# A change to a kernel

A Trainium2 kernel in raw Bass for eight cores. Each change is traced through the code before it is run; then its result is given, and at the end why.

## The inputs

The reference program's inputs, by name, type and shape, before any split over the cores:

~~~text
L0_attn_x: float32 [4, 1024, 128]
L0_attn_Wq: float32 [128, 128]
L0_attn_Wk: float32 [128, 128]
L0_attn_Wv: float32 [128, 128]
L0_attn_Wo: float32 [128, 128]
L0_attn_bo: float32 [128]
L0_attn_rel_emb: float32 [17]
L0_ffn_W_in: float32 [128, 128]
L0_ffn_b_in: float32 [128]
L0_ffn_W_gate: float32 [128, 8]
L0_ffn_b_gate: float32 [8]
L0_ffn_W1: float32 [8, 128, 512]
L0_ffn_b1: float32 [8, 512]
L0_ffn_W2: float32 [8, 512, 128]
L0_ffn_b2: float32 [8, 128]
L0_ffn_W_out: float32 [128, 128]
L0_ffn_b_out: float32 [128]
~~~

## The kernel

This version passes the check below. Parts that the changes do not touch are left out, as marked.

~~~python
from contextlib import ExitStack
from itertools import chain as one_after_another
import concourse.bass as bass
from concourse import mybir
F32 = mybir.dt.float32
BF16 = mybir.dt.bfloat16
I32 = mybir.dt.int32
ALU = mybir.AluOpType
ACT = mybir.ActivationFunctionType
AXX = mybir.AxisListType.X
P = 128
CORES = 8
BATCH = 4
SEQ = 1024
TILES = SEQ // P
QS = TILES // 2
CHUNK = 512
TPC = CHUNK // P
EXPERTS = 8
HID = 512
HT = HID // P
PIECES = 4
EPP = EXPERTS // PIECES
LOW_ROWS = 32
PAIR = LOW_ROWS + EXPERTS
HEADS = 16
HD = 8
CLIP = 16
GROUPS = HEADS // 4
BAND = P + CLIP
# ... lines 31 to 34 left out
LOWEST = -3e38
SCALE = float(HD) ** -0.5
def columns(*widths):
    at, out = 0, {}
    for name, n in widths:
        out[name] = slice(at, at + n)
# ... lines 41 to 49 stand in the diff
    c = np.zeros((P, K1_ALL), np.float32)
    p = np.arange(P)
# ... lines 52 to 59 left out
    c[:, K1["klo0"]] = (klo + (MASKED if padded else 0.0) * (r == 26))[:, None]
    c[:, K1["kbias"]] = 1.0 * ((r >= 24) & (r <= 26))[:, None]
# ... lines 62 to 69 stand in the diff
    with ctx:
        def sb(name, shape, dt=F32):
            return ctx.enter_context(nc.sbuf_tensor(name, shape, dt))
        def sem(name):
            return ctx.enter_context(nc.semaphore(name))
        PS = ctx.enter_context(nc.psum_tensor("PS", [P, 8, CHUNK], F32))
        bank = [PS[:, i, :] for i in range(8)]
        X = sb("X", [P, TILES, P])
# ... lines 78 to 84 stand in the diff
        weights = sb("weights", [P, 4, W_PART], BF16)
        w1_hi, w1_lo = (weights[:, k, :].rearrange("p (e h) -> p e h", e=EXPERTS) for k in (0, 1))
# ... lines 87 to 97 stand in the diff
        t_hi, t_lo = sb("t_hi", [P, SEQ], BF16), sb("t_lo", [P, SEQ], BF16)
        xnT, h32 = sb("xnT", [P, 2, CHUNK]), sb("h32", [P, 2, CHUNK])
        shared = sb("shared", [P, (EXPERTS + HT) * CHUNK])
        shared_at = [0]
        def part_of_shared(*shape):
# ... lines 103 to 105 left out
            first = shared_at[0]
            shared_at[0] += n
# ... lines 108 to 118 stand in the diff
        top1, top2, rt1, rt2 = (sb(n, [P, TILES]) for n in ("top1", "top2", "rt1", "rt2"))
# ... lines 120 to 131 left out
        RING = 4
        shared_at[0] = 0
        T, TD = part_of_shared(RING, 4, BAND), part_of_shared(RING, 4, P)
# ... lines 135 to 143 left out
        s_x = [sem(f"x_loaded{c}") for c in range(2)]
        s_k1, s_p1, s_p2 = sem("constants_loaded"), sem("first_parameters_loaded"), sem("parameters_loaded")
# ... lines 146 to 165 stand in the diff
            "k_first", "k_second", "v_full", "v_ready", "nmax_ready", "m_chain", "m4_ready", "nm_ready", "mt_full", "mt_done", "td_ready", "s_full",
            "exp_done", "pv_done", "cs_ready", "den_full", "rec_ready", "rexp_ready", "rb_full", "ctxn_ready",
            "o_full", "x_added")}
        b_full = [sem(f"attn_b_full{u}") for u in range(2)]
        b_free = [sem(f"attn_b_free{u}") for u in range(2)]
# ... lines 171 to 178 left out
        def advance(steps, n):
            for _ in range(n):
                next(steps, None)
# ... lines 182 to 184 left out
        reader = {3: None, 4: None, 5: None, 6: None, 7: None}
        def wait_bank(pe, b):
            if reader[b] is not None:
                pe.wait_ge(*reader[b])
        def dve_layer_norm(dve, t0, tiles, xn_ready):
            ts = slice(t0, t0 + tiles)
            for t in range(t0, t0 + tiles):
                ins = dve.bn_stats(bn[:, t, :], X[:, t, :])
            yield from gap(dve, ins)
            for t in range(t0, t0 + tiles):
                ins = dve.bn_aggr(mv[:, t, :], bn[:, t, :])
            yield from gap(dve, ins)
            yield from gap(dve, dve.tensor_scalar(var_eps[:, ts], mv[:, ts, 1], LN_EPS, None, ALU.add))
            yield from gap(dve, dve.tensor_scalar(rstd[:].bitcast(I32)[:, ts], var_eps[:].bitcast(I32)[:, ts], -0.5, ROOT_GUESS,
                                        ALU.mult, ALU.add))
            for _ in range(NEWTON_STEPS):
                yield from gap(dve, dve.scalar_tensor_tensor(out=newton[:, ts], in0=rstd[:, ts], scalar=-0.5, in1=rstd[:, ts],
                                                   op0=ALU.mult, op1=ALU.mult))
                yield from gap(dve, dve.tensor_tensor(newton[:, ts], newton[:, ts], var_eps[:, ts], ALU.mult))
                yield from gap(dve, dve.scalar_tensor_tensor(out=rstd[:, ts], in0=newton[:, ts], scalar=1.5, in1=rstd[:, ts],
                                                   op0=ALU.add, op1=ALU.mult))
            for t in range(t0, t0 + tiles):
                dve.tensor_scalar(xn[:, t, :], X[:, t, :], mv[:, t, 0:1], rstd[:, t:t + 1],
                                  ALU.subtract, ALU.mult).then_inc(xn_ready, 1)
                yield
# ... lines 210 to 216 left out
        PIECE = EPP * HID
        NEXT_PIECE = (0, 1, 4)
        def piece(k):
            return slice(k * PIECE, (k + 1) * PIECE)
# ... lines 221 to 235 stand in the diff
            return slice(t0, t0 + tiles)
        def tokens_of(n, c):
            t0, tiles = CHUNKS[n][c]
            return slice(P * t0, P * (t0 + tiles))
        def width_of(n, c):
# ... lines 241 to 251 stand in the diff
            start = width_of(n, c) * (q % UNIT_BUFFERS[n])
# ... lines 253 to 261 left out
            pe_transpose_tiles(pe, b, t0, tiles, F[n]["xn_ready"], normed(n, c) - tiles, F[n]["tr_full"])
# ... lines 263 to 270 left out
        def pe_ffn_gate(pe, n, c):
# ... lines 272 to 274 left out
            for k in range(CHUNKS[n][c][1]):
                ins = pe.matmul(bank[b][:, EXPERTS * k:EXPERTS * (k + 1)], h32[:, c, P * k:P * (k + 1)],
                                w_gate, start=(k == 0), stop=True, skip_group_check=True)
            ins.then_inc(F[n]["lg_full"], 1)
            reader[b] = (F[n]["lg_ready"], c + 1)
        def ffn_pe(pe, n):
            f, CH = F[n], len(CHUNKS[n])
# ... lines 282 to 288 stand in the diff
                    ins = pe.matmul(bank[7][0:PAIR, P * k:P * (k + 1)], route_pair[:, t0 + k, :], ident_bf[:],
# ... lines 290 to 362 stand in the diff
                            attn_pe_project(pe, 2 * (e - 5))
                    if e:
# ... lines 365 to 387 stand in the diff
                        attn_pe_project(pe, 2 * (e - 5) + 1)
            down(CH - 1, EXPERTS - 1)
# ... lines 390 to 396 stand in the diff
                           ACT.Identity).then_inc(F[n]["xnT_ready"], 1)
        def act_ffn_hidden_hi(act, n, c):
            act.wait_ge(F[n]["h32_ready"], c + 1)
            act.activation(t_hi[:, tokens_of(n, c)], h32[:, c, 0:width_of(n, c)],
                           ACT.Identity).then_inc(F[n]["hi_ready"], 1)
        def act_route_exp(act, n, c):
            ts = tiles_of(n, c)
            act.wait_ge(F[n]["rt_d"], c + 1)
            act.activation(rt2[:, ts], rt1[:, ts], ACT.Exp).then_inc(F[n]["rt_e"], 1)
        def ffn_act(act, n):
            f, CH = F[n], len(CHUNKS[n])
            def route_copy(c):
# ... lines 409 to 425 stand in the diff
                act.activation(neg_bf[:], neg, ACT.Identity).then_inc(s_bf, 1)
                act.wait_ge(s_p1, 16)
# ... lines 428 to 448 stand in the diff
                        act_ffn_hidden_hi(act, n, 1)
# ... lines 450 to 454 left out
                    if q >= 2:
                        act.wait_ge(f["dn_full"], q - 1)
                    width = width_of(n, c)
                    for k, (first, last, hi_by, _) in enumerate(PARTS[n]):
                        if q >= UNIT_BUFFERS[n]:
                            wait_part(act, n, "lo", q - UNIT_BUFFERS[n], k)
                        for ht in range(first, last):
# ... lines 462 to 473 stand in the diff
                        act_route_exp(act, 1, 0)
# ... lines 475 to 494 left out
        def dve_ffn_gate(dve, n, c):
            tiles = CHUNKS[n][c][1]
            dve.wait_ge(F[n]["lg_full"], c + 1)
            dve.tensor_tensor(logits[:, tiles_of(n, c), :],
                              bank[INPUT_BANKS[n, c][2]][:, 0:tiles * EXPERTS].rearrange("p (t e) -> p t e", t=tiles),
                              b_gate.unsqueeze(1).to_broadcast([P, tiles, EXPERTS]),
                              ALU.add).then_inc(F[n]["lg_ready"], 1)
            dve.wait_ge(F[n]["lg_ready"], c + 1)
        def largest(dve, bc, ordb, src, oh, top, tmp):
            yield from gap(dve, dve.tensor_reduce(top, src, AXX, ALU.max))
            yield from gap(dve, dve.tensor_tensor(oh, src, top.unsqueeze(2).to_broadcast(bc), ALU.is_ge))
            yield from gap(dve, dve.tensor_tensor(oh, oh, ordb, ALU.mult))
# ... lines 507 to 513 stand in the diff
            ordb = order.unsqueeze(1).to_broadcast(bc)
# ... lines 515 to 520 left out
            dve.tensor_tensor(r1, t2, t1, ALU.subtract).then_inc(F[n]["rt_d"], 1)
# ... lines 522 to 534 left out
        def ffn_dve(dve, n):
            f, CH = F[n], len(CHUNKS[n])
            def parts(c, e, between, n_between):
# ... lines 538 to 541 left out
                for k, (first, last, hi_by, lo_by) in enumerate(PARTS[n]):
                    hi, lo = mid_hi[:, s, first:last, 0:width], mid_lo[:, s, first:last, 0:width]
                    units = units_of(n, c, q, first, last)
                    if hi_by == "dve":
                        dve.wait_ge(f["mid32_ready"], q * HT + last)
                        dve.tensor_copy(hi, units).then_inc(f["hi_dve"], 1)
                        advance(between, n_between)
                    if lo_by == "dve":
# ... lines 550 to 591 stand in the diff
                for e in range(EXPERTS):
# ... lines 593 to 615 stand in the diff
                        if (c, e) == (0, 7):
                            dve_ffn_gate(dve, 2, 1)
                            small = route_weights(dve, 2, 1)
                        if (c, e) in ((0, 7), (1, 0)):
# ... lines 620 to 628 stand in the diff
                        dve_event(dve, "OD", LAST_BLOCK)
                    if (n, c, e) == (2, 0, 5):
# ... lines 631 to 675 stand in the diff
                    first, last, width = *PARTS[n][0][0:2], width_of(n, c)
                    wait_part(pool, n, "hi", q, 0)
                    if q >= 2:
# ... lines 679 to 704 stand in the diff
                                                  ALU.subtract))
            yield from gap(dve, dve.memset(A[:], 0.0))
            for dist in range(CLIP):
                yield from gap(dve, dve.scalar_tensor_tensor(out=A[:], in0=shift[:, 144 + dist:144 + dist + BAND],
                                                             scalar=rel_diff[:, dist:dist + 1], in1=A[:],
                                                             op0=ALU.mult, op1=ALU.add))
            yield from gap(dve, dve.tensor_copy(D[:], A[:, 0:CLIP]))
            yield from gap(dve, dve.tensor_scalar(A[:], A[:], rel[:, CLIP:CLIP + 1], None, ALU.add))
            dve.tensor_scalar(msk[:], neg, 0.0, None, ALU.is_lt)
            yield from gap(dve, dve.tensor_scalar(m2[:], A[:, CLIP:], -1.0, 1.0, ALU.mult, ALU.add))
            yield from gap(dve, dve.tensor_tensor(m2[:], m2[:], msk[:], ALU.mult))
            yield from gap(dve, dve.tensor_tensor(A[:, CLIP:], A[:, CLIP:], m2[:], ALU.add))
            dve.tensor_copy(A0[:, CLIP:], A[:, CLIP:])
            yield from gap(dve, dve.tensor_scalar(keep[:], c1[:, K1["pad"]], -1.0, 1.0, ALU.mult, ALU.add))
# ... lines 719 to 730 stand in the diff
            return w[:, i, :, :].rearrange("p g c -> p (g c)")
        def act_attention_weights(act, step):
            if step == 0:
                act.wait_ge(s_p2, 16)
                act.activation(sq_far[:], rel[:, CLIP:CLIP + 1], ACT.Identity, scale=SCALE).then_inc(s_scale, 1)
# ... lines 736 to 745 left out
        def pool_attention_weights(pool, step):
            if step == 0:
                pool.wait_ge(s_ahi, 1)
            if step < 3:
                pool.tensor_tensor(wa_flat(wa_lo, step), attention_weight(step), wa_flat(wa_hi, step), ALU.subtract)
            else:
                pool.tensor_tensor(wv_lo[:], wv, wv_hi[:], ALU.subtract).then_inc(s_aw, 1)
        FAR, NEAR, KEY_EVEN, KEY_ODD = range(4)
        PROJ = []
# ... lines 755 to 760 left out
        KEYS = [i for i, (what, _) in enumerate(PROJ) if what in (KEY_EVEN, KEY_ODD)]
# ... lines 762 to 767 left out
            pe_transpose_tiles(pe, b, TPC * chunk, TPC, a["xn_ready"], TPC * chunk, a["tr_full"])
# ... lines 769 to 803 left out
        def attn_dve_project(dve, i):
# ... lines 805 to 817 left out
            dve.scalar_tensor_tensor(out=keys_full(i)[:, lo:], in0=hi[:, lo:], scalar=c1[:, K1["klo"]],
                                     in1=src[:, lo:], op0=ALU.mult, op1=ALU.add).then_inc(a["pr_done"], 1)
        def key_place(i, j):
            what, g = PROJ[i]
# ... lines 822 to 829 stand in the diff
                ins = pool.tensor_tensor(key_place(i, j), keys_full(i).rearrange("p (s k) -> p s k", k=P),
                                         head.unsqueeze(2).to_broadcast([P, QS, P]), ALU.mult)
            if last == 4:
                ins.then_inc(a["k_ready"], 1)
        def attn_act_keys(act, i):
            act.wait_ge(a["pr_done"], i + 1)
            for j in range(4):
                head = c1[:, K1["head"].start + j:K1["head"].start + j + 1]
                ins = act.activation(key_place(i, j), keys_full(i).rearrange("p (s k) -> p s k", k=P), ACT.Identity,
# ... lines 839 to 846 stand in the diff
                ins = dve.tensor_scalar(key_place(i, j), keys_full(i).rearrange("p (s k) -> p s k", k=P),
# ... lines 848 to 867 left out
        STAGES = [(g, s) for slots in ((1, 0), (3, 2)) for pair in range(GROUPS // 2)
                  for g in (2 * pair, 2 * pair + 1) for s in slots]
        LAST_BLOCK = len(STAGES) // QS - 1
# ... lines 871 to 884 left out
        ROUTE_ROUNDS = 4
# ... lines 886 to 1206 left out
        def attention_act(act):
# ... lines 1208 to 1214 left out
            attn_act_keys(act, EVEN + 1)
# ... lines 1216 to 1222 stand in the diff
            attn_dve_input(dve, 1)
# ... lines 1224 to 1235 left out
        def _(sp):
# ... lines 1237 to 1243 left out
            sp.dma_start(c1[:], k1).then_inc(s_k1, 16)
            sp.dma_start(par1[:], p1).then_inc(s_p1, 16)
# ... lines 1246 to 1248 left out
            sp.dma_start(par2[:], p2).then_inc(s_p2, 16)
# ... lines 1250 to 1256 stand in the diff
        @block.gpsimd
# ... lines 1258 to 1282 left out
def kernel(**inputs):
# ... lines 1284 to 1286 left out
    def given(name):
        return np.asarray(inputs["L0_" + name])
    def rows(v):
        return np.repeat(v.reshape(1, -1), P, axis=0)
    def heads_three_times(w):
        v = np.zeros((P, HEADS, 32), np.float32)
# ... lines 1293 to 1311 stand in the diff
    for core in range(CORES):
        b, odd = divmod(core, 2)
        tiles = [max(t - 1 + odd, 0) for t in stored]
# ... lines 1315 to 1322 left out
    for core in range(CORES):
# ... lines 1324 to 1326 left out
~~~

## The check

Each version is built for the chip and then run in the instruction-level simulator with its race detector on. The run must end, and the outputs must be finite and agree with the reference within bounds. A version can fail by a data race, a semaphore race, a deadlock, NaN or inf, wrong values, a read of memory that it has not written, or a refusal by the build. The simulator fills memory that was never written with NaN and refuses most reads of bytes that still belong to an earlier tile. The race detector takes semaphore waits and drains, with what follows from them, as order. Queue order serves between TensorE's matmuls and transposes, except in the row-tile case below; on another engine it does not order a compute instruction's write after an earlier compute instruction's read, whatever the distance. It also counts as data races, when nothing orders them, two engines on one PSUM bank and 32-partition quadrant, reads included; two matmuls from different row tiles of one tiling mode into one bank and quadrant; and two Pool instructions in which different Q7 cores both read or both write the same 16 partitions, the cores being counted from each operand's start partition. A wait on an engine's compute instruction covers its earlier compute instructions. Most reads of SBUF or PSUM bytes last written under another tensor's name are refused, padding included.

## Change 1, to the kernel above

~~~diff
--- before.py
+++ after.py
@@ -41,9 +41,10 @@
         at += n
     return out, at
 K1, K1_ALL = columns(("ident", P), ("shift", 320), ("neg", P), ("qlo", 1), ("klo", 1), ("klo0", 1), ("qbias", 1),
-                     ("kbias", 1), ("pad", 1), ("order", EXPERTS), ("sel", EXPERTS), ("head", 4))
-P1, P1_ALL = columns(("w_in", P), ("w_gate", EXPERTS), ("b_in", 1), ("b_gate", EXPERTS), ("b1", EXPERTS * HT))
-P2, P2_ALL = columns(("b2", P), ("w_out", P), ("b_out", P), ("bo", P), ("rel", CLIP + 1), ("wv", P),
+                     ("kbias", 1), ("pad", 1), ("order", EXPERTS), ("head", 4))
+P1, P1_ALL = columns(("w_in", P), ("w_gate", EXPERTS), ("b_in", 1), ("b_gate", EXPERTS), ("b1", EXPERTS * HT),
+                     ("w_out", P), ("b2t", PAIR), ("b_out", P))
+P2, P2_ALL = columns(("bo", P), ("rel", CLIP + 1), ("wv", P),
                      ("wq", GROUPS * P), ("wk", GROUPS * P), ("wo", GROUPS * P))
 def consts(padded):
     import numpy as np
@@ -62,8 +63,6 @@
     c[:, K1["pad"]] = 1.0 if padded else 0.0
     c[:, K1["order"]] = EXPERTS - np.arange(EXPERTS)
     c[p, K1["head"].start + p // 32] = 1.0
-    for e in range(EXPERTS):
-        c[e, K1["sel"].start + e] = c[LOW_ROWS + e, K1["sel"].start + e] = 1.0
     return c
 def build(nc, x, k1, p1, p2, w1, w2, out):
     ctx = ExitStack()
@@ -78,7 +77,8 @@
         c1, par1, par2 = sb("c1", [P, K1_ALL]), sb("par1", [P, P1_ALL]), sb("par2", [P, P2_ALL])
         ident, shift, neg, order = (c1[:, K1[n]] for n in ("ident", "shift", "neg", "order"))
         w_in, w_gate, b_in, b_gate, b1 = (par1[:, P1[n]] for n in ("w_in", "w_gate", "b_in", "b_gate", "b1"))
-        b2, w_out, b_out, bo, rel, wv = (par2[:, P2[n]] for n in ("b2", "w_out", "b_out", "bo", "rel", "wv"))
+        w_out, b2t, b_out = (par1[:, P1[n]] for n in ("w_out", "b2t", "b_out"))
+        bo, rel, wv = (par2[:, P2[n]] for n in ("bo", "rel", "wv"))
         wq, wk = par2[:, P2["wq"]], par2[:, P2["wk"]]
         wo = par2[:, P2["wo"]].rearrange("p (g n) -> p g n", g=GROUPS)
         W_PART = EXPERTS * HID
@@ -87,11 +87,10 @@
         w2_hi, w2_lo = (weights[:, k, :].rearrange("p (e t d) -> p e t d", e=EXPERTS, t=HT) for k in (2, 3))
         stage_km = sb("stage_km", [P, 2 * W_PART])
         stage = stage_km[:].rearrange("p (w n) -> p w n", w=2)
+        w2_turned = stage[:, 1, :].rearrange("p (e t h) -> p e t h", e=EXPERTS, t=HT)
         KM = stage_km[:].bitcast(BF16).rearrange("p (g j s) -> p g j s", g=GROUPS, j=4)
         ident_bf, neg_bf = sb("ident_bf", [P, P], BF16), sb("neg_bf", [P, P], BF16)
-        sel = sb("sel", [PAIR, EXPERTS, P], BF16)
-        b2_hi, b2_lo = sb("b2_hi", [P, P], BF16), sb("b2_lo", [P, P], BF16)
-        half_b_out = sb("half_b_out", [P, P])
+        b2o, b2_hi, b2_lo = sb("b2o", [PAIR, P]), sb("b2_hi", [PAIR, P], BF16), sb("b2_lo", [PAIR, P], BF16)
         bn, mv = sb("bn", [P, TILES, 6]), sb("mv", [P, TILES, 2])
         rstd, var_eps, newton = sb("rstd", [P, TILES]), sb("var_eps", [P, TILES]), sb("newton", [P, TILES])
         xn = sb("xn", [P, TILES, P])
@@ -108,11 +107,7 @@
             return shared[:, first:first + n].rearrange(f"p ({' '.join(names)}) -> p {' '.join(names)}",
                                                         **dict(zip(names, shape)))
         mid32 = part_of_shared(HT, CHUNK)
-        def route_bc(e, width):
-            first = (HT * CHUNK) + e * width
-            return shared[:, first:first + width]
         mid_hi, mid_lo = sb("mid_hi", [P, 2, HT, CHUNK], BF16), sb("mid_lo", [P, 2, HT, CHUNK], BF16)
-        scaled, moT = sb("scaled", [P, 2, CHUNK]), sb("moT", [P, 2, CHUNK])
         routeT = sb("routeT", [PAIR, CHUNK], BF16)
         route_pair = sb("route_pair", [P, TILES, PAIR], BF16)
         logits, oh1, oh2, rtmp, route = (sb(n, [P, TILES, EXPERTS]) for n in ("logits", "oh1", "oh2", "rtmp", "route"))
@@ -146,20 +141,18 @@
         s_st1 = [sem(f"w1_staged{k}") for k in range(PIECES)]
         s_st2 = [sem(f"w2_staged{k}") for k in range(PIECES)]
         s_hi, s_lo = sem("w1_hi_ready"), sem("w1_lo_ready")
-        s_hi2, s_lo2 = sem("w2_hi_ready"), sem("w2_lo_ready")
+        s_fold, s_hi2, s_lo2 = sem("w2_folded"), sem("w2_hi_ready"), sem("w2_lo_ready")
         s_vc = sem("vector_chain")
         s_bf = sem("bf16_constants_ready")
-        s_b2hi, s_b2 = sem("b2_hi_ready"), sem("b2_ready")
-        s_half = sem("half_b_out_ready")
+        s_b2full, s_b2sum, s_b2hi, s_b2 = (sem("b2_" + n) for n in ("folded", "summed", "hi_ready", "ready"))
         s_zero, s_one = sem("zeros_ready"), sem("ones_ready")
         s_scale, s_scaled, s_ahi, s_aw = (sem("attention_" + n) for n in ("scale", "scaled", "hi", "weights_ready"))
         s_out = sem("stored")
         def ffn_semaphores(n):
             return {s: sem(f"ffn{n}_{s}") for s in (
                 "xn_ready", "tr_full", "xnT_ready", "h_full", "hi_ready", "h32_ready", "lo_ready", "lg_full",
-                "lg_ready", "rt_d", "rt_e", "route_ready", "rT_full", "rT_ready", "b2_full", "mo_init",
-                "bc_full", "bc_ready", "up_full", "mid32_ready", "hi_act", "hi_dve", "lo_dve", "lo_pool", "dn_full",
-                "scaled_ready", "added", "last_added", "fb_full", "x_biased", "x_done")}
+                "lg_ready", "rt_d", "rt_e", "route_ready", "rT_full", "rT_ready", "b2_full", "b2_added",
+                "up_full", "mid32_ready", "hi_act", "hi_dve", "lo_dve", "lo_pool", "dn_full", "added")}
         F = {1: ffn_semaphores(1), 2: ffn_semaphores(2)}
         a = {s_: sem("attn_" + s_) for s_ in (
             "xn_ready", "tr_full", "hi_ready", "lo_ready", "x_biased", "pr_full", "pr_hi", "pr_done", "k_ready",
@@ -221,15 +214,48 @@
         def act_w1_hi(act, k):
             act.wait_ge(s_st1[k], 16)
             act.activation(weights[:, 0, piece(k)], stage[:, 0, piece(k)], ACT.Identity).then_inc(s_hi, 1)
-        def act_w2_hi(act, k):
-            act.wait_ge(s_st2[k], 16)
-            act.activation(weights[:, 2, piece(k)], stage[:, 1, piece(k)], ACT.Identity).then_inc(s_hi2, 1)
-        def pool_w_lo(pool, k, part):
-            w, half = divmod(part, 2)
-            pool.wait_ge((s_hi, s_hi2)[w], k + 1)
-            cols = slice(k * PIECE + half * PIECE // 2, k * PIECE + (half + 1) * PIECE // 2)
-            pool.tensor_tensor(weights[:, 2 * w + 1, cols], stage[:, w, cols], weights[:, 2 * w, cols],
-                               ALU.subtract).then_inc((s_lo, s_lo2)[w], 1)
+        def pool_w1_lo(pool, k):
+            pool.wait_ge(s_hi, k + 1)
+            for half in range(2):
+                cols = slice(k * PIECE + half * PIECE // 2, k * PIECE + (half + 1) * PIECE // 2)
+                ins = pool.tensor_tensor(weights[:, 1, cols], stage[:, 0, cols], weights[:, 0, cols], ALU.subtract)
+            ins.then_inc(s_lo, 1)
+        def fold_bank(e):
+            return 4 + e if e < 2 else 7 - e % 2
+        def pe_fold(pe, e):
+            b = fold_bank(e)
+            if e % EPP == 0:
+                pe.wait_ge(s_st2[e // EPP], 16)
+            wait_bank(pe, b)
+            for ht in range(HT):
+                ins = pe.matmul(bank[b][:, P * ht:P * (ht + 1)], w2_turned[:, e, ht, :], w_out, start=(ht == 0),
+                                stop=True, skip_group_check=True)
+            ins.then_inc(s_fold, 1)
+            reader[b] = (s_lo2, e + 1)
+        def act_fold(act, e):
+            act.wait_ge(s_fold, e + 1)
+            act.activation(w2_hi[:, e, :, :].rearrange("p t d -> p (t d)"), bank[fold_bank(e)], ACT.Identity,
+                           scale=0.5).then_inc(s_hi2, 1)
+        def dve_fold(dve, e):
+            dve.wait_ge(s_hi2, e + 1)
+            dve.scalar_tensor_tensor(out=w2_lo[:, e, :, :].rearrange("p t d -> p (t d)"), in0=bank[fold_bank(e)],
+                                     scalar=0.5, in1=w2_hi[:, e, :, :].rearrange("p t d -> p (t d)"),
+                                     op0=ALU.mult, op1=ALU.subtract).then_inc(s_lo2, 1)
+        B2_BANK = 7
+        def pe_fold_bias(pe):
+            wait_bank(pe, B2_BANK)
+            pe.matmul(bank[B2_BANK][0:PAIR, 0:P], b2t, w_out, start=True, stop=True).then_inc(s_b2full, 1)
+            reader[B2_BANK] = (s_b2sum, 1)
+        def act_fold_bias(act):
+            act.wait_ge(s_b2sum, 1)
+            act.activation(b2_hi[:], b2o[:], ACT.Identity, scale=0.5).then_inc(s_b2hi, 1)
+        def dve_fold_bias(dve):
+            dve.wait_ge(s_b2full, 1)
+            dve.tensor_tensor(b2o[:], bank[B2_BANK][0:PAIR, 0:P], b_out[0:PAIR, :], ALU.add).then_inc(s_b2sum, 1)
+        def dve_fold_bias_lo(dve):
+            dve.wait_ge(s_b2hi, 1)
+            dve.scalar_tensor_tensor(out=b2_lo[:], in0=b2o[:], scalar=0.5, in1=b2_hi[:],
+                                     op0=ALU.mult, op1=ALU.subtract).then_inc(s_b2, 1)
         CHUNKS = {1: ((0, TPC), (TPC, TPC)), 2: ((0, QS // 2), (QS // 2, QS // 2))}
         def tiles_of(n, c):
             t0, tiles = CHUNKS[n][c]
@@ -241,11 +267,9 @@
             return P * CHUNKS[n][c][1]
         def normed(n, c):
             return sum(tiles for _, tiles in CHUNKS[n][:c + 1])
-        SPREAD = {(1, 0): 2, (1, 1): 1, (2, 0): 1, (2, 1): 2}
+        ROUTE_AT = {(1, 0): 6, (1, 1): 1, (2, 0): 1, (2, 1): 2}
         INPUT_BANKS = {(1, 0): (6, 7, 6), (1, 1): (4, 5, 6), (2, 0): (7, 7, 7), (2, 1): (4, 7, 6)}
-        def output_bank(n, c):
-            return 5 if (n, c) == (1, 0) else 6
-        PARTS = {1: ((0, 1, "act", "pool"), (1, 2, "dve", "dve"), (2, 3, "act", "dve"), (3, 4, "dve", "dve")),
+        PARTS = {1: ((0, 1, "act", "dve"), (1, 2, "act", "dve"), (2, 3, "act", "dve"), (3, 4, "act", "dve")),
                  2: ((0, 2, "act", "pool"), (2, 4, "dve", "dve"))}
         UNIT_BUFFERS = {1: 1, 2: 2}
         def units_of(n, c, q, first, last):
@@ -282,7 +306,7 @@
             def route_rows(c):
                 t0, tiles = CHUNKS[n][c]
                 if n == 1 and c == 0:
-                    pe.wait_ge(s_bf, 2)
+                    pe.wait_ge(s_bf, 1)
                 pe.wait_ge(f["route_ready"], c + 1)
                 wait_bank(pe, 7)
                 for k in range(tiles):
@@ -290,73 +314,66 @@
                                     start=(k == 0), stop=True, skip_group_check=True)
                 ins.then_inc(f["rT_full"], 1)
                 reader[7] = (f["rT_ready"], c + 1)
-            def broadcast(c, e):
-                b = 7 - e % 2
-                pe.wait_ge(f["rT_ready"], c + 1)
-                wait_bank(pe, b)
-                pe.matmul(bank[b][:, 0:width_of(n, c)], sel[:, e, :], routeT[:, 0:width_of(n, c)], start=True,
-                          stop=True).then_inc(f["bc_full"], 1)
-                reader[b] = (f["bc_ready"], c * EXPERTS + e + 1)
             def bias_sum(c):
                 if n == 1 and c == 0:
                     pe.wait_ge(s_b2, 1)
+                pe.wait_ge(f["rT_ready"], c + 1)
                 wait_bank(pe, 6)
-                o, r = bank[6][:, 0:width_of(n, c)], routeT[:, 0:width_of(n, c)]
-                pe.matmul(o, b2_hi[0:PAIR, :], r, start=True, stop=False)
-                pe.matmul(o, b2_lo[0:PAIR, :], r, start=False, stop=True).then_inc(f["b2_full"], 1)
-                reader[6] = (f["mo_init"], c + 1)
+                for k in range(CHUNKS[n][c][1]):
+                    o, r = bank[6][:, P * k:P * (k + 1)], routeT[:, P * k:P * (k + 1)]
+                    pe.matmul(o, r, b2_hi[:], start=(k == 0), stop=False, skip_group_check=True)
+                    ins = pe.matmul(o, r, b2_lo[:], start=False, stop=True, skip_group_check=True)
+                ins.then_inc(f["b2_full"], 1)
+                reader[6] = (f["b2_added"], c + 1)
             def up(c, e):
                 cols, width = tokens_of(n, c), width_of(n, c)
                 if n == 1 and c == 0 and e % EPP == 0:
-                    pe.wait_ge(s_lo, 2 * (e // EPP + 1))
+                    pe.wait_ge(s_lo, e // EPP + 1)
                 if e == 0:
                     pe.wait_ge(f["hi_ready"], c + 1)
                     pe.wait_ge(f["lo_ready"], c + 1)
                 for ht in range(HT):
                     i = (c * EXPERTS + e) * HT + ht
                     if i >= HT:
-                        pe.wait_ge(f["mid32_ready"], i + 1 - HT)
+                        pe.wait_ge(f["hi_act" if n == 1 else "mid32_ready"], i + 1 - HT)
                     w_h, w_l = w1_hi[:, e, P * ht:P * (ht + 1)], w1_lo[:, e, P * ht:P * (ht + 1)]
                     pe.matmul(bank[ht][:, 0:width], w_h, t_hi[:, cols], start=True, stop=False)
                     pe.matmul(bank[ht][:, 0:width], w_h, t_lo[:, cols], start=False, stop=False)
                     pe.matmul(bank[ht][:, 0:width], w_l, t_hi[:, cols], start=False, stop=True).then_inc(f["up_full"], 1)
             def down(c, e):
                 s, q = e % 2, c * EXPERTS + e
-                if n == 1 and c == 0 and e % EPP == 0:
-                    pe.wait_ge(s_lo2, 2 * (e // EPP + 1))
+                if n == 1 and c == 0:
+                    pe.wait_ge(s_lo2, e + 1)
                 wait_bank(pe, 4 + s)
-                o, width = bank[4 + s][:, 0:width_of(n, c)], width_of(n, c)
                 for k, (first, last, _, _) in enumerate(PARTS[n]):
                     wait_part(pe, n, "hi", q, k)
                     wait_part(pe, n, "lo", q, k)
                     for ht in range(first, last):
-                        m_h, m_l = mid_hi[:, s, ht, 0:width], mid_lo[:, s, ht, 0:width]
-                        pe.matmul(o, w2_hi[:, e, ht, :], m_h, start=(ht == 0), stop=False)
-                        pe.matmul(o, w2_hi[:, e, ht, :], m_l, start=False, stop=False)
-                        ins = pe.matmul(o, w2_lo[:, e, ht, :], m_h, start=False, stop=(ht == HT - 1))
+                        for t in range(CHUNKS[n][c][1]):
+                            o, cols = bank[4 + s][:, P * t:P * (t + 1)], slice(P * t, P * (t + 1))
+                            m_h, m_l = mid_hi[:, s, ht, cols], mid_lo[:, s, ht, cols]
+                            pe.matmul(o, m_h, w2_hi[:, e, ht, :], start=(ht == 0 and t == 0), stop=False,
+                                      skip_group_check=True)
+                            pe.matmul(o, m_h, w2_lo[:, e, ht, :], start=False, stop=False, skip_group_check=True)
+                            ins = pe.matmul(o, m_l, w2_hi[:, e, ht, :], start=False, stop=(ht == HT - 1),
+                                            skip_group_check=True)
                 ins.then_inc(f["dn_full"], 1)
-                reader[4 + s] = (f["scaled_ready"], q + 1)
-            def output(c):
-                b = output_bank(n, c)
-                pe.wait_ge(f["last_added"], c + 1)
-                wait_bank(pe, b)
-                for k in range(CHUNKS[n][c][1]):
-                    ins = pe.matmul(bank[b][:, P * k:P * (k + 1)], moT[:, c, P * k:P * (k + 1)], w_out,
-                                    start=(k == 0), stop=True, skip_group_check=True)
-                ins.then_inc(f["fb_full"], 1)
-                reader[b] = (f["x_done"], c + 1)
+                reader[4 + s] = (f["added"], q + 1)
             if n == 1:
                 pe.wait_ge(s_k1, 16)
                 pe.wait_ge(s_p1, 16)
                 pe_ffn_transposes(pe, n, 0)
                 pe_ffn_hidden(pe, n, 0)
+                pe_fold(pe, 0)
                 pe_ffn_gate(pe, n, 0)
+                pe_fold(pe, 1)
+                pe_fold_bias(pe)
             for c in range(CH):
                 for e in range(EXPERTS):
                     up(c, e)
                     if n == 2 and c == 0 and e < 2:
                         pe_event(pe, ("N", "N2")[e], LAST_BLOCK)
-                    if e == SPREAD[n, c]:
+                    if e == ROUTE_AT[n, c]:
                         route_rows(c)
                     if c and n == 1:
                         if e >= 5:
@@ -365,23 +382,14 @@
                         down(c, e - 1)
                     elif c:
                         down(0, EXPERTS - 1)
-                    if (n, c, e) == (1, 1, 1):
-                        output(0)
+                    if n == 1 and c == 0 and e < EXPERTS - 2:
+                        pe_fold(pe, e + 2)
                     if (n, c, e) == (1, 1, 3):
                         attn_pe_input(pe, 0)
                     if (n, c, e) == (2, 0, 1):
                         pe_event(pe, "O", LAST_BLOCK)
-                    if (n, c, e) == (2, 1, 6):
-                        output(0)
-                    if e == SPREAD[n, c]:
-                        broadcast(c, 0)
-                        broadcast(c, 1)
-                    if 1 <= e - SPREAD[n, c] <= 3:
-                        k = e - SPREAD[n, c] - 1
-                        if k == 0:
-                            bias_sum(c)
-                        broadcast(c, 2 * k + 2)
-                        broadcast(c, 2 * k + 3)
+                    if e == ROUTE_AT[n, c] + 1:
+                        bias_sum(c)
                     if c == 0 and 4 <= e <= 6:
                         (pe_ffn_transposes, pe_ffn_hidden, pe_ffn_gate)[e - 4](pe, n, 1)
                     if c and n == 1 and e >= 5:
@@ -390,7 +398,6 @@
             if n == 1:
                 for i in BEHIND:
                     attn_pe_project(pe, i)
-            output(CH - 1)
         def act_ffn_transposed(act, n, c):
             act.wait_ge(F[n]["tr_full"], c + 1)
             act.activation(xnT[:, c, 0:width_of(n, c)], bank[INPUT_BANKS[n, c][0]][:, 0:width_of(n, c)],
@@ -409,17 +416,6 @@
                 act.wait_ge(f["rT_full"], c + 1)
                 act.activation(routeT[:, 0:width_of(n, c)], bank[7][0:PAIR, 0:width_of(n, c)],
                                ACT.Identity).then_inc(f["rT_ready"], 1)
-            def broadcast_copy(c, e):
-                q = c * EXPERTS + e
-                act.wait_ge(f["bc_full"], q + 1)
-                if c:
-                    act.wait_ge(f["scaled_ready"], q + 1 - EXPERTS)
-                act.activation(route_bc(e, width_of(n, c)), bank[7 - e % 2][:, 0:width_of(n, c)],
-                               ACT.Identity).then_inc(f["bc_ready"], 1)
-            def start_sum(c):
-                act.wait_ge(f["b2_full"], c + 1)
-                act.activation(moT[:, c, 0:width_of(n, c)], bank[6][:, 0:width_of(n, c)],
-                               ACT.Identity).then_inc(f["mo_init"], 1)
             if n == 1:
                 act.wait_ge(s_k1, 16)
                 act.activation(ident_bf[:], ident, ACT.Identity)
@@ -428,21 +424,16 @@
                 act_ffn_transposed(act, n, 0)
                 act_w1_hi(act, 0)
                 act_ffn_hidden_hi(act, n, 0)
-                act_w2_hi(act, 0)
+                act_fold(act, 0)
             for c in range(CH):
                 for e in range(EXPERTS):
                     s, q = e % 2, c * EXPERTS + e
                     if n == 1 and c == 0 and e in NEXT_PIECE:
                         act_w1_hi(act, NEXT_PIECE.index(e) + 1)
-                        act_w2_hi(act, NEXT_PIECE.index(e) + 1)
-                    if e == SPREAD[n, c] + 1:
+                    if n == 1 and c == 0 and e < EXPERTS - 1:
+                        act_fold(act, e + 1)
+                    if e == ROUTE_AT[n, c] + 1:
                         route_copy(c)
-                        broadcast_copy(c, 0)
-                        broadcast_copy(c, 1)
-                    if 2 <= e - SPREAD[n, c] <= 4:
-                        k = e - SPREAD[n, c] - 2
-                        broadcast_copy(c, 2 * k + 2)
-                        broadcast_copy(c, 2 * k + 3)
                     if n == 1 and c == 0 and e == 5:
                         act_ffn_transposed(act, 1, 1)
                     if c == 0 and e == 6:
@@ -462,12 +453,15 @@
                             act.wait_ge(f["up_full"], q * HT + ht + 1)
                             act.activation(units_of(n, c, q, ht, ht + 1)[:, 0, :], bank[ht][:, 0:width], ACT.Relu,
                                            bias=b1[:, HT * e + ht:HT * e + ht + 1]).then_inc(f["mid32_ready"], 1)
-                        if hi_by == "act":
+                            if n == 1:
+                                act.activation(mid_hi[:, s, ht, 0:width], bank[ht][:, 0:width], ACT.Relu,
+                                               bias=b1[:, HT * e + ht:HT * e + ht + 1]).then_inc(f["hi_act"], 1)
+                        if n == 2 and hi_by == "act":
                             act.wait_ge(f["mid32_ready"], q * HT + last)
                             act.activation(mid_hi[:, s, first:last, 0:width], units_of(n, c, q, first, last),
                                            ACT.Identity).then_inc(f["hi_act"], 1)
-                    if e == SPREAD[n, c] + 1:
-                        start_sum(c)
+                    if (n, c, e) == (1, 0, 0):
+                        act_fold_bias(act)
                     if (n, c, e) == (2, 0, 4):
                         act_ffn_transposed(act, 2, 1)
                     if (n, c, e) == (1, 0, 0):
@@ -507,7 +501,6 @@
             yield from gap(dve, dve.tensor_reduce(tmp, oh, AXX, ALU.max))
             yield from gap(dve, dve.tensor_tensor(oh, ordb, tmp.unsqueeze(2).to_broadcast(bc), ALU.is_equal))
         STEPS_TO_EXP = 12
-        SECOND_NORM_FIRST = 10
         def route_weights(dve, n, c):
             ts = tiles_of(n, c)
             bc = [P, CHUNKS[n][c][1], EXPERTS]
@@ -550,42 +543,31 @@
                         wait_part(dve, n, "hi", q, k)
                         dve.tensor_tensor(lo, units, hi, ALU.subtract).then_inc(f["lo_dve"], 1)
                         advance(between, n_between)
-            def scale(c, e):
-                q = c * EXPERTS + e
+            def add(c, e):
+                q, (t0, tiles) = c * EXPERTS + e, CHUNKS[n][c]
                 dve.wait_ge(f["dn_full"], q + 1)
-                dve.wait_ge(f["bc_ready"], q + 1)
-                if q >= 2:
-                    dve.wait_ge(f["added"], q - 1 - (q - 1) // EXPERTS)
-                width = width_of(n, c)
-                product, total = scaled[:, q % 2, 0:width], moT[:, c, 0:width]
-                dve.tensor_tensor(product, bank[4 + e % 2][:, 0:width], route_bc(e, width),
-                                  ALU.mult).then_inc(f["scaled_ready"], 1)
-                if e == EXPERTS - 1:
-                    dve.wait_ge(f["scaled_ready"], q + 1)
-                    dve.wait_ge(f["added"], (EXPERTS - 1) * (c + 1))
-                    dve.tensor_tensor(total, total, product, ALU.add).then_inc(f["last_added"], 1)
-            def add_output(c):
-                tiles = CHUNKS[n][c][1]
-                Xc = X[:, tiles_of(n, c), :]
-                dve.wait_ge(f["x_biased"], c + 1)
-                dve.wait_ge(f["fb_full"], c + 1)
-                dve.scalar_tensor_tensor(out=Xc, in0=bank[output_bank(n, c)][:, 0:P * tiles].rearrange(
-                                             "p (t d) -> p t d", t=tiles),
-                                         scalar=0.5, in1=Xc, op0=ALU.mult, op1=ALU.add).then_inc(f["x_done"], 1)
+                if q:
+                    dve.wait_ge(f["added"], q)
+                for k in range(tiles):
+                    ins = dve.scalar_tensor_tensor(out=X[:, t0 + k, :], in0=bank[4 + e % 2][:, P * k:P * (k + 1)],
+                                                   scalar=route[:, t0 + k, e:e + 1], in1=X[:, t0 + k, :],
+                                                   op0=ALU.mult, op1=ALU.add)
+                ins.then_inc(f["added"], 1)
+            def add_bias(c, e):
+                t0, tiles = CHUNKS[n][c]
+                Xc = X[:, t0:t0 + tiles, :]
+                dve.wait_ge(f["b2_full"], c + 1)
+                dve.wait_ge(f["added"], c * EXPERTS + e)
+                dve.tensor_tensor(Xc, bank[6][:, 0:P * tiles].rearrange("p (t d) -> p t d", t=tiles), Xc,
+                                  ALU.add).then_inc(f["b2_added"], 1)
+                dve.wait_ge(f["b2_added"], c + 1)
             if n == 1:
                 dve.wait_ge(s_x[0], 16)
                 finish(dve_layer_norm(dve, *CHUNKS[n][0], f["xn_ready"]))
-                dve.wait_ge(s_k1, 16)
-                dve.tensor_copy(sel[:], c1[0:PAIR, K1["sel"]].unsqueeze(2).to_broadcast([PAIR, EXPERTS, P])
-                                ).then_inc(s_bf, 1)
-                dve.wait_ge(s_x[1], 16)
-                second_norm = dve_layer_norm(dve, *CHUNKS[n][1], f["xn_ready"])
-                advance(second_norm, SECOND_NORM_FIRST)
-                dve.wait_ge(s_p1, 16)
                 dve_ffn_hidden(dve, n, 0)
-                advance(second_norm, 2)
                 dve_ffn_hidden_lo(dve, n, 0)
                 dve_ffn_gate(dve, n, 0)
+                dve_fold(dve, 0)
             points = sum(part[2:4].count("dve") for part in PARTS[n])
             small = route_weights(dve, n, 0) if n == 1 else iter(())
             for c in range(CH):
@@ -593,23 +575,23 @@
                     pace = 3 * n
                     if n == 1:
                         if (c, e) == (0, 0):
-                            pace = 0
-                            advance(small, STEPS_TO_EXP)
+                            pace = 1
+                            dve_fold_bias(dve)
+                            advance(small, STEPS_TO_EXP - 3)
                         if (c, e) == (0, 2):
-                            small = one_after_another(second_norm, dve_band(dve))
-                        if c == 0 and 2 <= e <= 6:
-                            pace = 2
+                            dve.wait_ge(s_x[1], 16)
+                            small = one_after_another(dve_layer_norm(dve, *CHUNKS[n][1], f["xn_ready"]), dve_band(dve))
                         if (c, e) == (0, 6):
                             dve_ffn_hidden(dve, 1, 1)
                         if (c, e) == (0, 7):
                             dve_ffn_gate(dve, 1, 1)
-                            small, pace = route_weights(dve, 1, 1), 2
-                            advance(small, STEPS_TO_EXP - points * pace)
+                            small = route_weights(dve, 1, 1)
                         if (c, e) == (1, 2):
-                            dve.wait_ge(f["x_done"], 1)
+                            dve.wait_ge(f["added"], EXPERTS)
                             small, pace = dve_layer_norm(dve, 0, TPC, a["xn_ready"]), 4
                     else:
                         if (c, e) == (0, 2):
+                            dve.wait_ge(a["x_added"], LAST_BLOCK + 1)
                             small = dve_layer_norm(dve, *CHUNKS[2][1], F[2]["xn_ready"])
                         if c == 0 and e in (2, 3):
                             pace = 5
@@ -620,9 +602,11 @@
                             pace = 4
                         if c == 0 and e < 2:
                             dve_event(dve, ("ND", "N2D")[e], LAST_BLOCK)
-                    if e == SPREAD[n, c] + 1:
-                        scale(c, 0)
+                    if n == 1 and c == 0 and e < EXPERTS - 1:
+                        dve_fold(dve, e + 1)
                     parts(c, e, small, pace)
+                    if (n, c, e) == (1, 0, 0):
+                        dve_fold_bias_lo(dve)
                     if (n, c, e) in ((1, 0, 1), (1, 0, 6), (1, 1, 0), (1, 1, 2), (2, 0, 3), (2, 1, 1)):
                         finish(small)
                     if (n, c, e) == (2, 0, 1):
@@ -631,45 +615,35 @@
                         dve_ffn_hidden(dve, 2, 1)
                     if c == 0 and e == 6:
                         dve_ffn_hidden_lo(dve, n, 1)
-                    if c and e == 0:
-                        scale(0, EXPERTS - 1)
-                    if (n, c, e) in ((1, 1, 1), (2, 1, 7)):
-                        add_output(0)
                     if (n, c) == (1, 1):
                         if e == 3:
                             attn_dve_input(dve, 0)
                         if e >= 5:
                             attn_dve_project(dve, 2 * (e - 5))
-                    if SPREAD[n, c] == 2 and e == 3:
-                        scale(c, 1)
-                    if e > SPREAD[n, c]:
-                        scale(c, e - 1)
+                    if e:
+                        if (n, c, e) == (2, 1, 1):
+                            add(0, EXPERTS - 1)
+                        add(c, e - 1)
+                        if e == ROUTE_AT[n, c] + 1:
+                            add_bias(c, e)
+                    elif c and n == 1:
+                        add(0, EXPERTS - 1)
                     if (n, c) == (1, 1) and e >= 5:
                         attn_dve_project(dve, 2 * (e - 5) + 1)
-            scale(CH - 1, EXPERTS - 1)
+            add(CH - 1, EXPERTS - 1)
             if n == 1:
                 for i in BEHIND:
                     attn_dve_project(dve, i)
-            add_output(CH - 1)
         def ffn_pool(pool, n):
             f, CH = F[n], len(CHUNKS[n])
-            def add(c, e):
-                q = c * EXPERTS + e
-                pool.wait_ge(f["scaled_ready"], q + 1)
-                if e == 0:
-                    pool.wait_ge(f["mo_init"], c + 1)
-                else:
-                    pool.wait_ge(f["added"], (EXPERTS - 1) * c + e)
-                total = moT[:, c, 0:width_of(n, c)]
-                pool.tensor_tensor(total, total, scaled[:, q % 2, 0:width_of(n, c)], ALU.add).then_inc(f["added"], 1)
-            def bias_x(c):
-                Xc = X[:, tiles_of(n, c), :]
-                pool.wait_ge(f["xn_ready"], normed(n, c))
-                pool.tensor_tensor(Xc, Xc, half_b_out[:].unsqueeze(1).to_broadcast([P, CHUNKS[n][c][1], P]),
-                                   ALU.add).then_inc(f["x_biased"], 1)
             if n == 1:
-                for part in range(4):
-                    pool_w_lo(pool, 0, part)
+                for k in range(PIECES):
+                    pool_w1_lo(pool, k)
+                for step in range(4):
+                    pool_attention_weights(pool, step)
+                for part in range(2):
+                    attn_pool_keys(pool, KEYS[0], 2 * part, 2 * part + 2)
+                return
             for c in range(CH):
                 for e in range(EXPERTS):
                     s, q = e % 2, c * EXPERTS + e
@@ -679,26 +653,6 @@
                         pool.wait_ge(f["dn_full"], q - 1)
                     pool.tensor_tensor(mid_lo[:, s, first:last, 0:width], units_of(n, c, q, first, last),
                                        mid_hi[:, s, first:last, 0:width], ALU.subtract).then_inc(f["lo_pool"], 1)
-                    if c and e == 0:
-                        add(0, EXPERTS - 2)
-                    if SPREAD[n, c] == 2 and e in (3, 4):
-                        add(c, e - 3)
-                    if e >= 2 * SPREAD[n, c]:
-                        add(c, e - 2)
-                    if n == 1 and c == 0:
-                        if e < 2 * (PIECES - 1):
-                            pool_w_lo(pool, e // 2 + 1, 2 * (e % 2))
-                            pool_w_lo(pool, e // 2 + 1, 2 * (e % 2) + 1)
-                        if e == 0:
-                            pool_small_biases(pool)
-                    if e == 6:
-                        bias_x(c)
-                    if n == 1 and c == 1:
-                        if 1 <= e <= 4:
-                            pool_attention_weights(pool, e - 1)
-                        if e >= 6:
-                            attn_pool_keys(pool, KEYS[0], 2 * (e - 6), 2 * (e - 6) + 2)
-            add(CH - 1, EXPERTS - 2)
         def dve_band(dve):
             dve.wait_ge(s_p2, 16)
             yield from gap(dve, dve.tensor_scalar(rel_diff[:], rel[:, 0:CLIP], rel[:, CLIP:CLIP + 1], None,
@@ -719,12 +673,6 @@
             dve.tensor_scalar(D0[:], D[:], keep[:], None, ALU.mult)
             yield from gap(dve, dve.tensor_scalar(A0[:, 0:CLIP], A[:, 0:CLIP], keep[:], c1[:, K1["pad"]],
                                                   ALU.mult, ALU.add))
-        def pool_small_biases(pool):
-            pool.wait_ge(s_p2, 16)
-            pool.tensor_scalar(half_b_out[:], b_out, 0.5, None, ALU.mult)
-            pool.tensor_copy(b2_hi[:], b2).then_inc(s_b2hi, 1)
-            pool.wait_ge(s_b2hi, 1)
-            pool.tensor_tensor(b2_lo[:], b2, b2_hi[:], ALU.subtract).then_inc(s_b2, 1)
         def attention_weight(i):
             return (wq_sc[:, 0, :], wq_sc[:, 1, :], wk)[i]
         def wa_flat(w, i):
@@ -822,8 +770,8 @@
             return KM[:, g, j, :].rearrange("p (s two k) -> p s two k", two=2, k=P)[:, :, int(what == KEY_ODD), :]
         def attn_pool_keys(pool, i, first=0, last=4):
             if i == KEYS[0]:
-                pool.wait_ge(s_lo, 2 * PIECES)
-                pool.wait_ge(s_lo2, 2 * PIECES)
+                pool.wait_ge(s_lo, PIECES)
+                pool.wait_ge(s_lo2, EXPERTS)
             pool.wait_ge(a["pr_done"], i + 1)
             for j in range(first, last):
                 head = c1[:, K1["head"].start + j:K1["head"].start + j + 1]
@@ -839,8 +787,8 @@
                                      scale=head)
             ins.then_inc(a["k_second"], 1)
         def attn_dve_keys(dve, i):
-            dve.wait_ge(s_lo, 2 * PIECES)
-            dve.wait_ge(s_lo2, 2 * PIECES)
+            dve.wait_ge(s_lo, PIECES)
+            dve.wait_ge(s_lo2, EXPERTS)
             dve.wait_ge(a["pr_done"], i + 1)
             for j in range(4):
                 head = c1[:, K1["head"].start + j:K1["head"].start + j + 1]
@@ -1216,7 +1164,7 @@
             for kind, i in EVENTS:
                 act_event(act, kind, i)
         def attention_dve(dve):
-            dve.wait_ge(F[1]["x_done"], 2)
+            dve.wait_ge(F[1]["added"], 2 * EXPERTS)
             finish(dve_layer_norm(dve, TPC, TPC, a["xn_ready"]))
             for i in BESIDE:
                 attn_dve_project(dve, i)
@@ -1250,7 +1198,7 @@
             load_experts(2)
             load_experts(3)
             for c, (t0, tiles) in enumerate(CHUNKS[2]):
-                sp.wait_ge(F[2]["x_done"], c + 1)
+                sp.wait_ge(F[2]["added"], EXPERTS * (c + 1))
                 sp.dma_start(out[t0:t0 + tiles].rearrange("t p d -> p t d"),
                              X[:, t0:t0 + tiles, :]).then_inc(s_out, 16)
             sp.wait_ge(s_out, 16 * len(CHUNKS[2]))
@@ -1293,19 +1241,19 @@
         for r in range(3):
             v[:, :, HD * r:HD * (r + 1)] = w.reshape(P, HEADS, HD)
         return v.reshape(P, HEADS * 32)
+    b2t = np.zeros((P, PAIR), np.float32)
+    b2t[:, 0:EXPERTS] = b2t[:, LOW_ROWS:PAIR] = given("ffn_b2").T
     p1 = np.concatenate([given("ffn_W_in"), given("ffn_W_gate"), given("ffn_b_in").reshape(P, 1),
-                         rows(given("ffn_b_gate")), given("ffn_b1").reshape(EXPERTS * HT, P).T], axis=1)
-    b2 = np.zeros((P, P), np.float32)
-    b2[0:EXPERTS] = b2[LOW_ROWS:PAIR] = given("ffn_b2")
+                         rows(given("ffn_b_gate")), given("ffn_b1").reshape(EXPERTS * HT, P).T,
+                         given("ffn_W_out"), b2t, rows(given("ffn_b_out"))], axis=1)
     wo = np.zeros((4, 32, GROUPS, P), np.float32)
     wo[:, 0:HD] = given("attn_Wo").reshape(GROUPS, 4, HD, P).transpose(1, 2, 0, 3)
-    p2 = np.concatenate([b2, given("ffn_W_out"), rows(given("ffn_b_out")), rows(given("attn_bo")),
+    p2 = np.concatenate([rows(given("attn_bo")),
                          rows(given("attn_rel_emb")), given("attn_Wv"), heads_three_times(given("attn_Wq")),
                          heads_three_times(given("attn_Wk")), wo.reshape(P, GROUPS * P)], axis=1)
     shared = {"p1": np.ascontiguousarray(p1), "p2": np.ascontiguousarray(p2),
               "w1": np.ascontiguousarray(given("ffn_W1").transpose(1, 0, 2).reshape(P, EXPERTS * HID)),
-              "w2": np.ascontiguousarray(given("ffn_W2").reshape(EXPERTS, HT, P, P).transpose(2, 0, 1, 3)
-                                         .reshape(P, EXPERTS * HID))}
+              "w2": np.ascontiguousarray(given("ffn_W2").transpose(2, 0, 1).reshape(P, EXPERTS * HID))}
     x = given("attn_x").reshape(BATCH, TILES, P, P)
     stored = [2 * s + 1 for s in range(QS)] + [2 * s for s in range(QS)]
     per_core = []
~~~

### Trace

1. Inventory, in diff order.
- `K1` loses `sel`. `P1` gains `w_out`, `b2t`, `b_out`, and `P2` loses `b2`, `w_out`, `b_out`.
- `sel`, `half_b_out`, `scaled`, `moT`, `route_bc` go. `w2_turned` views `stage[:, 1]`. `b2o` is new, and `b2_hi`/`b2_lo` become [40,128].
- Semaphores: `s_fold`, `s_b2full`, `s_b2sum`, `b2_added` are new. `scaled_ready`, `x_done`, `x_biased` (ffn), `bc_*`, `mo_init`, `fb_full` go. `s_lo` counts 1 per piece, `s_lo2` 1 per expert.
- Fold helpers use banks 4, 5, then 7/6, with the bias on bank 7.
- `ROUTE_AT` replaces `SPREAD`. `PARTS[1]` is all act/dve.
- PE: `bias_sum` and `down` become token-major, and `output` goes. ACT applies Relu twice for n=1.
- DVE: `add` and `add_bias` accumulate into `X`. Pool for n=1 does only w1 lows, attention weights and keys.
- The norm, key, store and host layouts follow.

2. Algebra of the fold. `w2` is now [d, e, h]. With `w2_turned[:, e, ht, :]` stationary and `w_out` moving, the output is W2[h,:]·W_out, [128,128]. Four outputs fill 512 columns. `start=(ht == 0)` clears the bank's bits and the other three find clear bits and overwrite, as the Trainium skill's PSUM page states for disjoint columns. ACT writes bf16(0.5·v) and DVE writes 0.5·v − hi. One PSUM tensor input on DVE: legal. Values agree with the old 0.5·(sum·W_out).

3. Bias. `b2t` [128,40] gives rows 0..39, and `b_out` is added to every row. Does 0.5·b_out arrive exactly once? Route weights in high rows 0..7 plus low rows 32..39 sum to the route, whose total is taken as 1. Rows 8..31 of `b2o` now hold b_out where the old `b2` held zeros, so columns 8..31 of `route_pair` must be zero. Their writer is in left-out lines. Finite values were already required there, since `sel` and `b2` multiplied them by zero. This stays a small unseen risk.

4. `down`: `matmul(o, m_h, w2_hi)` has tokens as columns of the stationary operand and d as columns of the moving one, so o is [tokens, d]. Only ht=0, t=0 has start. Tile t=1's first matmul overwrites, later ones add. `add` multiplies by `route[:, t, e]`, one value per token partition, and `in1=X` is SBUF. Correct and legal.

5. PE banks, chunk (1,0). Prologue: transposes bank 6, hidden 7, fold 0 bank 4, gate 6, fold 1 bank 5, bias 7 (after hidden's reader). e=0: fold 2 on bank 7 waits `s_b2sum`≥1. e=1: `down(0,0)` on bank 4 waits `s_lo2`≥1, then fold 3 on bank 6 waits `lg_ready`≥1. e=4: fold 6 waits `s_lo2`≥5, and transposes on bank 4 wait `added`≥3. e=5: fold 7 waits `s_lo2`≥6, and hidden on bank 5 waits `added`≥4. e=6: `route_rows` on bank 7 waits `s_lo2`≥7, and gate on bank 6 waits `s_lo2`≥8. e=7: `bias_sum` waits `lg_ready`≥2. In each fold DVE follows ACT by `s_hi2`, so the two never read one bank together.

6. Can those waits close a cycle? ACT e=1 needs fold 2, which PE issues after `up(0,0)`, itself needing `s_lo`≥1, `hi_ready`≥1 and `lo_ready`≥1. DVE `dve_fold(e+1)` needs ACT's fold at the same e, placed ahead of that e's Relus. At PE e=4 the transposes need `xn_ready` for the second chunk. DVE starts that norm at e=2 with 4 points × pace 3 = 12 advances per expert. Parts 2, 3 and 4 need only `up` up to e=4, so 36 advances are available. The 13 gaps before the xn writes, plus 4 tiles, make 17 (`gap` is left out). It completes in time.

7. Route exponent: 9 advances plus 4 in `parts(0,0)` make 13, past `STEPS_TO_EXP`=12. If the 13th waits on `rt_e`, it comes after the last low part. ACT's Relus for e=0 are then free, and `act_fold_bias` needs only `s_b2sum`, issued earlier on DVE. For chunk 1, 12 advances in `parts(0,7)` equal the old total.

8. `bank[ht]` now has two ACT reads. PE waits `hi_act` for n=1, incremented by the second Relu once per ht, so i+1−HT matches. ACT's write of `mid_hi` slot s at q waits `dn_full`≥q−1, hence PE's read at q−2. `mid32` reuse waits the low of q−1.

9. `X` order. `add` waits `added`≥q. `add_bias(0,7)` follows `add(0,6)`, count 7, and waits on `b2_added` before `add(0,7)`. Chunk (1,1): `add_bias` at e=2 waits 10, present after `add(1,1)`. Chunk (2,0): 2. Chunk (2,1), e=3: 11. Could the first `add` overtake the norm's reads of `X`? `dn_full` descends from `xn_ready`, so no. The store waits 8 and 16, counts that include the earlier bias additions.

10. `route` reads: `finish(small)` at (1,0,1), (1,1,0), (2,1,1) precedes the first add of each of those chunks. Does that order same-engine read after write? `dn_full` alone does not prove it in (1,0), where `route_rows` is at e=6. The end of `route_weights` is left out. It makes a high/low pair, and a low part has to read the finished `route` after a chained wait. Plausible, not visible.

11. Removed DVE waits on `s_k1`, `s_p1`: `h_full` and `lg_full` come from PE after it waited on both. `s_bf` has one increment left, from ACT, and PE waits 1. `routeT` rewrite at chunk 1 follows `rT_full`≥2, later on PE than `bias_sum(0)`, and matmuls complete in order.

12. KM over `stage_km`: Pool and DVE wait `s_lo`≥4, `s_lo2`≥8. The latter descends from `s_fold`≥8, after PE's last `w2_turned` read. ACT's keys follow by `up_full` and its own fold waits.

13. Pool attention weights lost the interleaved `hi_act` waits. Steps 1..3 rely on the one `s_ahi`≥1 at step 0. The ACT increment is left out. A single target of 1 fits an increment after the last high part. Likewise the new `x_added`≥`LAST_BLOCK + 1` = 4 needs one increment per block, with OD for block 3 at (2,0,1), ahead of the wait.

14. Space: `sel`, `half_b_out`, `scaled`, `moT` leave and only small tensors arrive, so no sum is needed.

15. No printed line yields a fault. The riskiest new access is `add` into `X`, closed by `dve.wait_ge(f["added"], q)`. Leftover risks are `route` read early, the `s_ahi` count and the `x_added` count. The forecast is a pass.

Verdict before the run: it passes the check (chance of passing: 77 in 100).

### Result

The version passed the check. It also gave the right result on a Trainium2 chip.

## Why change 1 passed

A near version failed with a data race:

~~~text
RaceCondition: Single-core race (core 0)
READ(X) without proper synchronization with prior op WRITE(X) which is DVE instruction #629, but this READ is only synchronized with DVE instructions through #627.
Prior Instruction I-1341 : DVE TensorTensor wait:S[attn_x_added]>=3 out=[dt.float32@X_set+256:[[1024, 128], [1, 256]]] in=[dt.float32@PS_set+3072:[[4096, 128], [1, 256]], dt.float32@X_set+256:[[1024, 128], [1, 256]]] op=AluOpType.add  update:S[attn_x_added]++1
Current Instruction I-1348 : DVE BNStats out=[dt.float32@bn_set+12:[[48, 128], [1, 6]]] in=[dt.float32@X_set+256:[[1024, 128], [1, 128]]] 
~~~

From that version to this one:

~~~diff
--- before.py
+++ after.py
@@ -592,4 +592,5 @@
                     else:
                         if (c, e) == (0, 2):
+                            dve.wait_ge(a["x_added"], LAST_BLOCK + 1)
                             small = dve_layer_norm(dve, *CHUNKS[2][1], F[2]["xn_ready"])
                         if c == 0 and e in (2, 3):
~~~

The easiest place to break was the second norm of the last layer. At `(c, e) == (0, 2)` it starts `dve_layer_norm(dve, *CHUNKS[2][1], ...)`, whose `bn_stats` reads X tiles 2 and 3. DVE itself wrote those tiles shortly before, in the `"OD"` event for `LAST_BLOCK`, issued at (2, 0, 1). The change removed the route broadcasts and their ACT copies. Before it, the order probably came through `broadcast(c, 1)`: it reused bank 6, which the message shows the write reading (`PS_set+3072`), and ACT copied that bank out ahead of its Relus at e == 2, for which DVE's parts wait by `mid32_ready`. The `bc_ready` wait in `scale(c, 0)` covered only the broadcast on bank 7. This is inferred, since the event bodies are left out.

The near version shows the gap. I-1341 adds into X at offset 256, 256 elements wide (tiles 2 and 3). I-1348, a BNStats, reads the 128 elements at 256 (tile 2). The reader is ordered only through DVE #627, and the writer is #629. The one differing line, `dve.wait_ge(a["x_added"], LAST_BLOCK + 1)`, closes it. `STAGES` has 16 entries and `QS` is 4, so the wait is for 4. I-1341 waits for 3 and adds 1, so the wait needs exactly that write.

The deciding rule is that DVE queue order does not make a read after a write on the same engine safe. The message applies it, and the Trainium skill's VectorE page reports stale reads without a semaphore.

The trace in hindsight. The forecast was right. The deciding place was only half covered. Step 13 noticed the new `x_added` wait, but checked only that its count could be met. It did not say that the wait orders DVE's read of X after DVE's own write. Step 9 asked about `add` and the norm's reads, not about a norm reading what `"OD"` wrote, and step 15 named `add` as the riskiest access.

The message's wait for 3 and `++1` support step 13's count of 4. The pass settles, for this program, the doubts left on unprinted lines: the zero columns of `route_pair` (step 3), whether the norm's steps fit in time (step 6), the order of `route` (step 10) and the `s_ahi` target (step 13).

To carry over. When a change removes or moves waits on VectorE, check each later read of a buffer that VectorE itself wrote shortly before, and find the semaphore wait that still covers the last write.
